# A change to a kernel

A Trainium2 kernel in Tile for eight cores. Each change is traced through the code before it is run; then its result is given, and at the end why.

## The inputs

From the reference program:

~~~python
kernel_name = 'mk_macaron_d1_jaxref_r8_4bf8b1'
~~~

The reference program's inputs, by name, type and shape, before any split over the cores:

~~~text
L0_attn_x: bfloat16 [4, 512, 256]
L0_attn_Wq: bfloat16 [256, 256]
L0_attn_bq: bfloat16 [256]
L0_attn_Wk: bfloat16 [256, 256]
L0_attn_bk: bfloat16 [256]
L0_attn_Wv: bfloat16 [256, 256]
L0_attn_bv: bfloat16 [256]
L0_attn_Wo: bfloat16 [256, 256]
L0_attn_bo: bfloat16 [256]
L0_ffn_Wg: bfloat16 [8, 256, 256]
L0_ffn_Wu: bfloat16 [8, 256, 256]
L0_ffn_Wd: bfloat16 [8, 256, 256]
L0_ffn_Wr: bfloat16 [256, 8]
L0_ffn_temperature: bfloat16 [1]
~~~

## The kernel

This version passes the check below.

~~~python
import numpy as np
import concourse.bass as bass
import concourse.tile as tile
from concourse import mybir
from concourse.libnrt import (
    TRN2_NUM_CORES_PER_NODE,
    PhysicalAddress,
    get_dma_mask_from_physical,
    logical_to_physical_core_id,
)
from concourse.masks import make_identity
BF = mybir.dt.bfloat16
F32 = mybir.dt.float32
ALU = mybir.AluOpType
ACT = mybir.ActivationFunctionType
AX = mybir.AxisListType
POOL = mybir.EngineType.Pool
P = 128
D = 256
E = 8
F = 256
H = 16
HD = 16
LN_EPS = 1e-5
G_CENTER = float(1.0 / np.e)
G_LOWER = float(0.5 - np.log(4.0 / 3.0))
G_UPPER = 0.5
CHIP = list(range(8))
LNEXP = "natural_log_exp_and_others"
SILU = "silu_and_others"
BIG = 1e30
SC = float(1.0 / np.sqrt(HD))
def input_shard_spec():
    return {
        "L0_attn_x": (("core_a", "core_b"), "hbm", None),
        "L0_attn_Wq": ("hbm", None),
        "L0_attn_Wk": ("hbm", None),
        "L0_attn_Wv": ("hbm", None),
        "L0_attn_bq": ("hbm",),
        "L0_attn_bk": ("hbm",),
        "L0_attn_bv": ("hbm",),
    }
def _route(arm, rank):
    lg = arm.logical - arm.logical % 8 + rank
    slot = arm.node_id_4
    dst = logical_to_physical_core_id(lg % TRN2_NUM_CORES_PER_NODE, slot & 1, trn_type="TRN2")
    pa = PhysicalAddress.from_phys(dst)
    mask = get_dma_mask_from_physical(arm.pa.phys, dst)
    return pa, mask
def _phys_tables_equal():
    n = TRN2_NUM_CORES_PER_NODE
    a = [logical_to_physical_core_id(i, 0, trn_type="TRN2") for i in range(n)]
    b = [logical_to_physical_core_id(i, 1, trn_type="TRN2") for i in range(n)]
    return a == b
def _n_engines(mask):
    return bin(mask).count("1")
def kernel(tc: tile.TileContext, ins: dict, outs: list) -> None:
    nc = tc.nc
    n_arms = TRN2_NUM_CORES_PER_NODE if _phys_tables_equal() else 4 * TRN2_NUM_CORES_PER_NODE
    with (
        tc.sbuf_pool(name="const", bufs=1) as cp,
        tc.sbuf_pool(name="work", bufs=2) as wp,
        tc.psum_pool(name="ps", bufs=4) as pp,
    ):
        xall = [cp.tile([P, 2, 2, P], BF, name=f"xall{b}") for b in range(2)]
        xc = [cp.tile([P, 2, P], BF, name=f"xc{b}") for b in range(2)]
        gath = [cp.tile([P, 8, D], BF, name=f"gath{b}") for b in range(2)]
        shared = [t[:] for t in xall + xc + gath]
        with tc.collective(replica_groups=[CHIP], shared_outs=shared, sems=7) as cc:
            with tc.manual_schedule(engines={mybir.EngineType.PE}):
                Kernel(tc, ins, outs[0], n_arms, cp, wp, pp, xall, xc, gath, cc).run()
class Kernel:
    def __init__(self, tc, ins, out, n_arms, cp, wp, pp, xall, xc, gath, cc):
        self.tc, self.nc, self.ins, self.out, self.n_arms = tc, tc.nc, ins, out, n_arms
        self.cp, self.wp, self.pp = cp, wp, pp
        self.xall, self.xc, self.gath, self.cc = xall, xc, gath, cc
        self.n_routers = 0
        self.chain = None
    def s_slot(self, shape, dt=F32):
        return self.pp.tile(shape, dt, name="s", tag="s", bufs=4)
    def t_slot(self, shape, dt=F32):
        return self.pp.tile(shape, dt, name="t", tag="t", bufs=3)
    def c_slot(self, shape, dt=F32):
        return self.pp.tile(shape, dt, name="c", tag="c", bufs=1)
    def mm(self, o, l, r, start, stop=True):
        self.nc.tensor.matmul(o, l, r, start=start, stop=stop, skip_group_check=True)
    def warm(self, n, cols=512):
        if n:
            w = self.t_slot([P, 512])
            for _ in range(n):
                self.mm(w[:, 0:cols], self.ones[:, 0:P], self.ones[:, 0:cols], True)
    def order(self, ins, after):
        if after is not None:
            self.tc.add_manual_dep(
                ins.ins,
                after.ins.name,
                mybir.DependencyInfo(mybir.DependencyClass.NoSync, mybir.DependencyReason.DATA),
                reason="engine order",
            )
    def table(self, name, after=None):
        self.order(self.nc.scalar.preload_act_table_set(name), after)
    def setup(self):
        nc, cp, ins = self.nc, self.cp, self.ins
        xa = self.xa = cp.tile([P, 2, D], BF, name="xa")
        nc.sync.dma_start(out=xa[:], in_=ins["L0_attn_x"][0].rearrange("(n p) d -> p n d", p=P))
        wr = self.wr = cp.tile([P, 2, E], BF, name="wr")
        nc.scalar.dma_start(out=wr[:], in_=ins["L0_ffn_Wr"][:, :].rearrange("(c p) e -> p c e", p=P))
        temp = self.temp = cp.tile([P, 1], BF, name="temp")
        nc.scalar.dma_start(out=temp[:], in_=ins["L0_ffn_temperature"][:].unsqueeze(0).broadcast_to([P, 1]))
        ones = self.ones = cp.tile([P, 512], BF, name="ones")
        nc.vector.memset(ones[:], 1.0)
        eps = self.eps = cp.tile([P, 1], F32, name="eps")
        nc.vector.memset(eps[:], LN_EPS)
        half = self.half = cp.tile([P, 1], F32, name="half")
        nc.vector.memset(half[:], -0.5)
        self.table(LNEXP)
        dbias = self.dbias = cp.tile([P, 1], F32, name="dbias")
        nc.vector.memset(dbias[:], (0.5 - G_CENTER) / 0.6)
        ident = self.ident = cp.tile([P, P], BF, name="ident")
        make_identity(nc, ident[:])
        self.fbvs = [cp.tile([P, nb, 14], F32, name=f"fbv{nb}{i}") for i, nb in enumerate((2, 2))]
        for t in self.fbvs:
            for i in range(6):
                nc.gpsimd.memset(t[:, :, 8 + i : 9 + i], -1.0 - i)
        wg = self.wg = cp.tile([P, E, 2, F], BF, name="wg")
        wu = self.wu = cp.tile([P, E, 2, F], BF, name="wu")
        wd = self.wd = cp.tile([P, E, 2, D], BF, name="wd")
        src = {
            "g": (wg, ins["L0_ffn_Wg"][:, :, :].rearrange("e (c p) f -> p e c f", p=P)),
            "u": (wu, ins["L0_ffn_Wu"][:, :, :].rearrange("e (c p) f -> p e c f", p=P)),
            "d": (wd, ins["L0_ffn_Wd"][:, :, :].rearrange("e (c p) f -> p e c f", p=P)),
        }
        def load(k, p):
            t, a = src[k]
            for e in (2 * p, 2 * p + 1):
                nc.sync.dma_start(out=t[:, e], in_=a[:, e])
        for p in range(2):
            load("g", p)
            load("u", p)
        self.bqk = cp.tile([P, 2, 8, 32], BF, name="bqk")
        nc.gpsimd.memset(self.bqk[:], 0.0)
        nc.gpsimd.memset(self.bqk[0:1, 1, :, HD : HD + 1], 1.0)
        self.bo = cp.tile([P, D], BF, name="bo")
        nc.gpsimd.memset(self.bo[:], 0.0)
        for i, k in enumerate("qk"):
            nc.gpsimd.dma_start(
                out=self.bqk[0:1, i, :, 0:HD], in_=ins[f"L0_attn_b{k}"][:].rearrange("(h d) -> h d", d=HD).unsqueeze(0)
            )
        self.boT = cp.tile([P, 2], BF, name="boT")
        nc.gpsimd.dma_start(out=self.boT[:], in_=ins["L0_attn_bo"][:].rearrange("(c p) -> p c", p=P))
        nc.gpsimd.dma_start(out=self.bo[0:1, :], in_=ins["L0_attn_bo"][:].unsqueeze(0))
        self.bvT = cp.tile([P, 1], BF, name="bvT")
        nc.gpsimd.dma_start(out=self.bvT[:], in_=ins["L0_attn_bv"][:].unsqueeze(1))
        self.wraw = {}
        for p in range(2, 4):
            load("g", p)
            load("u", p)
        for k in "qkv":
            w = cp.tile([P, D], BF, name=f"wraw_{k}")
            nc.sync.dma_start(out=w[:], in_=ins[f"L0_attn_W{k}"][:, :])
            self.wraw[k] = w
        w = self.wraw["o"] = cp.tile([P, 2, D], BF, name="wraw_o")
        nc.sync.dma_start(out=w[:], in_=ins["L0_attn_Wo"][:, :].rearrange("(c p) i -> p c i", p=P))
        for p in range(4):
            load("d", p)
        self.pid_sp = nc.sync.snap(nc.sync.partition_id())
    def setup_late(self):
        nc, cp = self.nc, self.cp
        self.negq = cp.tile([P, 2, P], BF, name="negq")
        self.cap = cp.tile([P, 2, P], BF, name="cap")
        for t, sgn, keep, fill in ((self.negq, 1, 0.0, -BIG), (self.cap, -1, BIG, 0.0)):
            nc.gpsimd.memset(t[:], keep)
            nc.gpsimd.affine_select(
                out=t[:],
                in_=t[:],
                pattern=[[0, 2], [-sgn, P]],
                compare_op=ALU.is_ge,
                fill=fill,
                base=0,
                channel_multiplier=sgn,
            )
        self.va = cp.tile([P, 4, 8, HD + 1], BF, name="va")
        nc.gpsimd.memset(self.va[:, :, :, HD : HD + 1], 1.0)
        self.ex = [cp.tile([P, n, 4, 32], BF, name=f"ex{i}") for i, n in enumerate((1, 1, 2, 2, 2))]
        for t in self.ex:
            nc.gpsimd.memset(t[:], 0.0)
        self.wqk = cp.tile([P, 2, 2, 8, 32], BF, name="wqk")
        nc.gpsimd.memset(self.wqk[:], 0.0)
    def ln_stats(self, src, mv):
        st = self.wp.tile([P, 6], F32, name="st")
        self.nc.vector.bn_stats(st[:], src)
        return lambda: self.nc.vector.bn_aggr(mv, st[:])
    def ln_rstd(self, mv, rs):
        nc = self.nc
        lv = self.wp.tile([P, 1], F32, name="lv")
        nc.scalar.activation(lv[:], mv[:, 1:2], ACT.Ln, bias=self.eps[:], scale=1.0)
        self.last_exp = nc.scalar.activation(rs, lv[:], ACT.Exp, scale=-0.5)
    def ln_rstd_pool(self, mv, rs):
        nc = self.nc
        lv = self.wp.tile([P, 1], F32, name="lv")
        nc.gpsimd.tensor_tensor(lv[:], mv[:, 1:2], self.eps[:], ALU.add)
        nc.gpsimd.tensor_tensor(rs, lv[:], self.half[:], ALU.pow)
    def ln_norm(self, src, mv, rs):
        xn = self.wp.tile([P, D], BF, name="xn")
        self.nc.vector.tensor_scalar(xn[:], src, mv[:, 0:1], rs, ALU.subtract, ALU.mult)
        return xn
    def ln_b(self, xn, xnT):
        self.ln_t(xn, xnT)()
    def ln_t(self, xn, xnT, slot=None, copy=None):
        nc = self.nc
        pt = (slot or self.t_slot)([P, 2 * P], BF)
        for c in range(2):
            nc.tensor.transpose(pt[:, c * P : (c + 1) * P], xn[:, c * P : (c + 1) * P], self.ident[:])
        return lambda: (copy or nc.vector.tensor_copy)(xnT, pt[:])
    def router(self, lgs, mv, rs):
        nc = self.nc
        nb = 2
        k = f"_{self.n_routers}"
        fbv = self.fbvs[self.n_routers]
        self.n_routers += 1
        def tile(shape, name, dt=F32):
            return self.cp.tile(shape, dt, name=name + k)
        t = tile([P, nb, E], "t_lg")
        rsi = tile([P, nb], "rsi")
        for b in range(nb):
            nc.vector.scalar_tensor_tensor(t[:, b, :], self.sneg[:], mv[:, b, 0:1], lgs[b](), ALU.mult, ALU.add)
            yield
        nc.vector.tensor_scalar(rsi[:], rs[:], self.invt[:], None, ALU.mult)
        yield
        th = tile([P, nb, E], "th")
        for b in range(nb):
            nc.scalar.activation(th[:, b, :], t[:, b, :], ACT.Tanh, scale=rsi[:, b : b + 1])
        dist = tile([P, nb, E], "dist")
        nc.scalar.activation(dist[:], th[:], ACT.Abs, bias=self.dbias[:], scale=0.5 / 0.6)
        nc.scalar.activation(dist[:], dist[:], ACT.Tanh)
        yield
        zone = tile([P, nb, E], "zone")
        nc.vector.tensor_scalar(zone[:], th[:], 2.0 * G_LOWER - 1.0, None, ALU.is_ge)
        nc.vector.scalar_tensor_tensor(zone[:], th[:], 2.0 * G_UPPER - 1.0, zone[:], ALU.is_le, ALU.mult)
        fb = fbv[:, :, 0:8]
        ex = tile([P, nb, E], "ex")
        nc.vector.tensor_scalar(ex[:], dist[:], 1.0, None, ALU.add)
        nc.vector.reciprocal(ex[:], ex[:])
        nc.vector.tensor_scalar(fb, ex[:], 2.0, -1.0, ALU.mult, ALU.add)
        yield
        rep = tile([P, nb, 8], "rep")
        hit = tile([P, nb, 14], "hit")
        nc.vector.tensor_tensor(ex[:], fb, fb, ALU.mult)
        for b in range(nb):
            nc.vector.max(rep[:, b, :], fb[:, b, :])
        nc.vector.tensor_tensor(ex[:], ex[:], fb, ALU.mult)
        two = tile([P, nb], "two")
        nc.vector.tensor_tensor(two[:], rep[:, :, 0], rep[:, :, 1], ALU.add)
        nc.vector.tensor_copy(rep[:, :, 2:8], fbv[:, :, 8:14])
        wz = tile([P, nb, E], "wz")
        ws = tile([P, nb], "ws")
        nc.vector.tensor_tensor(wz[:], ex[:], zone[:], ALU.mult)
        for b in range(nb):
            nc.vector.match_replace(hit[:, b, :], rep[:, b, :], fbv[:, b, :], -9.0)
        nc.vector.tensor_reduce(ws[:], wz[:], AX.X, ALU.add)
        sel = tile([P, nb, E], "sel")
        nc.vector.scalar_tensor_tensor(sel[:], hit[:, :, 0:8], -8.0, fb, ALU.is_lt, ALU.mult)
        none = tile([P, nb], "none")
        nc.vector.tensor_scalar(none[:], ws[:], 1e-8, None, ALU.is_lt)
        nc.vector.scalar_tensor_tensor(two[:], ws[:], 1e-8, two[:], ALU.is_lt, ALU.mult)
        for b in range(nb):
            nc.vector.scalar_tensor_tensor(
                wz[:, b, :], sel[:, b, :], none[:, b : b + 1], wz[:, b, :], ALU.mult, ALU.add
            )
        nc.vector.tensor_tensor(ws[:], ws[:], two[:], ALU.add)
        nc.vector.tensor_scalar(ws[:], ws[:], 1e-8, 2.0, ALU.max, ALU.mult)
        nc.vector.reciprocal(ws[:], ws[:])
        wt = tile([P, nb, E], "wt", BF)
        self.chain = nc.vector.tensor_tensor(wt[:], wz[:], ws[:].unsqueeze(2).broadcast_to([P, nb, E]), ALU.mult)
        yield wt
    def spread(self, wt, wb, b, i):
        nc = self.nc
        for g in range(2):
            pw = self.s_slot([P, 4, P])
            for e in range(4):
                nc.tensor.matmul(
                    pw[:, e, :],
                    wt[:, i, 4 * g + e : 4 * g + e + 1].broadcast_to([P, P]),
                    self.ident[:],
                    start=True,
                    stop=True,
                )
            nc.scalar.copy(wb[:, b, 4 * g : 4 * g + 4, :], pw[:])
    def gate_up(self, p, b, xnT, spare=False):
        self.gate_up_mm(p, b, xnT, spare)()
    def gate_up_mm(self, p, b, xnT, spare=False, mid=None):
        nc = self.nc
        g = self.s_slot([P, 2, 2, P])
        u = (self.c_slot if spare else self.t_slot)([P, 2, 2, P])
        for ps, w in ((g, self.wg), (u, self.wu)):
            if ps is u and mid:
                mid()
            for e in range(2):
                for fc in range(2):
                    for c in range(2):
                        self.mm(
                            ps[:, e, fc, :], w[:, 2 * p + e, c, fc * P : (fc + 1) * P], xnT[:, c, :], c == 0, c == 1
                        )
        def rest():
            sg = self.wp.tile([P, 2, 2, P], BF, name="sg", bufs=3)
            self.last_silu = nc.scalar.activation(sg[:], g[:], ACT.Silu)
            h = self.wp.tile([P, 2, 2, P], BF, name="h", bufs=8)
            self.order(nc.vector.tensor_tensor(h[:], u[:], sg[:], ALU.mult), self.chain)
            self.hs[p, b] = h
        return rest
    def weigh(self, p, b, wb, eng):
        hw = self.wp.tile([P, 2, 2, P], BF, name="hw", bufs=8)
        eng.tensor_tensor(
            hw[:],
            self.hs[p, b][:],
            wb[:, b, 2 * p : 2 * p + 2, :].unsqueeze(2).broadcast_to([P, 2, 2, P]),
            ALU.mult,
        )
        self.hs[p, b] = hw
    def down(self, p, b, y, first, last):
        hw = self.hs[p, b]
        for e in range(2):
            for fc in range(2):
                self.mm(
                    y[:],
                    hw[:, e, fc, :],
                    self.wd[:, 2 * p + e, fc, :],
                    first and e == 0 and fc == 0,
                    last and e == 1 and fc == 1,
                )
    def downs(self, b, res=None):
        y = self.c_slot([P, D]) if b == 0 else self.s_slot([P, D])
        if res is not None:
            self.mm(y[:], self.ident[:], res, True, False)
        for p in range(4):
            self.down(p, b, y, res is None and p == 0, p == 3)
        return y
    def weighs(self, b, wb):
        for p in range(4):
            self.weigh(p, b, wb, self.nc.gpsimd if p == 2 else self.nc.vector)
    def attn_weights(self):
        nc, cp = self.nc, self.cp
        self.wv = cp.tile([P, 2, P], BF, name="wv")
        pb = self.s_slot([P, 4])
        for i in range(2):
            for ch in range(2):
                w = self.bqk[:, i, 4 * ch : 4 * ch + 4, :].rearrange("p h r -> p (h r)")
                self.mm(pb[:, 2 * i + ch : 2 * i + ch + 1], w, self.ones[:, 0:1], i == 0 and ch == 0)
        self.bT = cp.tile([P, 4], F32, name="bT")
        nc.vector.tensor_copy(self.bT[:], pb[:])
        self.bvf = cp.tile([P, 1], F32, name="bvf")
        nc.vector.tensor_copy(self.bvf[:], self.bvT[:])
        pt = self.s_slot([P, 3, 2, P], BF)
        for i, k in enumerate("qkv"):
            for c in range(2):
                nc.tensor.transpose(pt[:, i, c, :], self.wraw[k][:, c * P : (c + 1) * P], self.ident[:])
        def copies():
            for i in range(2):
                nc.scalar.copy(self.wqk[:, i, :, :, 0:HD], pt[:, i].rearrange("p c (h d) -> p c h d", d=HD))
            nc.scalar.copy(self.wv[:], pt[:, 2])
        return copies
    def out_weights(self):
        nc, cp = self.nc, self.cp
        self.wo = cp.tile([P, 2, D], BF, name="wo")
        self.wor = cp.tile([P, 2, 2, E], BF, name="wor")
        pt = self.s_slot([P, 2, 2, P], BF)
        pw = self.s_slot([P, 2, E])
        for c in range(2):
            for oc in range(2):
                nc.tensor.transpose(pt[:, c, oc, :], self.wraw["o"][:, oc, c * P : (c + 1) * P], self.ident[:])
        for c in range(2):
            for oc in range(2):
                self.mm(pw[:, c, :], self.wraw["o"][:, oc, c * P : (c + 1) * P], self.wr[:, oc, :], c == 0 and oc == 0)
        nc.scalar.copy(self.wo[:], pt[:].rearrange("p c o t -> p c (o t)"))
        nc.vector.tensor_copy(self.wor[:, 0], pw[:])
        nc.vector.tensor_tensor(self.wor[:, 1], pw[:], self.wor[:, 0], ALU.subtract)
    def qkv(self, b):
        nc = self.nc
        x = self.xall[b]
        ps = [self.s_slot([P, 2, 2, P]) for _ in range(2)]
        for i in (1, 0):
            for ch in range(2):
                for c in range(2):
                    w = self.wqk[:, i, c, 4 * ch : 4 * ch + 4, :].rearrange("p h r -> p (h r)")
                    self.mm(ps[i][:, ch], w, x[:, :, c, :], c == 0, c == 1)
        for ch in range(2):
            nc.vector.tensor_scalar(self.kT[:, ch, b:4:2, :], ps[1][:, ch], self.bT[:, 2 + ch : 3 + ch], None, ALU.add)
            nc.scalar.activation(
                self.qT[:, ch, b:4:2, :], ps[0][:, ch], ACT.Identity, bias=self.bT[:, ch : ch + 1], scale=1.0
            )
        v = self.s_slot([P, 2, P])
        for n in range(2):
            for c in range(2):
                self.mm(v[:, n, :], x[:, n, c, :], self.wv[:, c, :], n == 0 and c == 0, c == 1)
        nc.scalar.copy(self.va[:, b:4:2, :, 0:HD], v[:].rearrange("p n (h d) -> p n h d", d=HD))
    GROUPS = (("x", 0), ("x", 1), ("y", 0), ("y", 1), ("z", None))
    def parts(self, g):
        kind, ch = self.GROUPS[g]
        if kind == "x":
            return [(ch, 3, 0, 4)]
        if kind == "y":
            return [(ch, 2, 0, 3), (ch, 0, 3, 1)]
        return [(0, 1, 0, 2), (1, 1, 2, 2)]
    def diagonal(self, g, tile):
        kind = self.GROUPS[g][0]
        return tile[:, 3:4, :] if kind == "x" else tile[:, 2:4, :] if kind == "y" else tile[:, 1:4:2, :]
    def scores(self, g, half):
        nc = self.nc
        tiles = []
        for j in (2 * half, 2 * half + 1):
            t = self.s_slot([P, 4, P])
            if j % 2 < 1:
                self.fill(t)
            d = self.diagonal(g, t)
            self.mm(d, self.ident[:], self.negq[:, 0 : d.shape[1], :], True)
            tiles.append((j, t))
        todo = []
        for i in range(len(self.parts(g))):
            for j, t in tiles:
                ch, qb, col, nk = self.parts(g)[i]
                r = slice(32 * j, 32 * j + 32)
                todo.append((t[:, col : col + nk, :], self.qT[r, ch, qb, :], self.kT[r, ch, 0:nk, :], False))
        def maxima():
            for j, t in tiles:
                ps = self.parts(g)
                if self.GROUPS[g][0] == "z":
                    nc.vector.tensor_reduce(
                        self.ex[g][:, :, j, HD],
                        t[:].rearrange("p (a k) t -> p a (k t)", a=2),
                        AX.X,
                        ALU.max,
                        negate=True,
                    )
                else:
                    for i, (ch, qb, col, nk) in enumerate(ps):
                        nc.vector.tensor_reduce(
                            self.ex[g][:, i, j, HD : HD + 1],
                            t[:, col : col + nk, :].rearrange("p k t -> p (k t)"),
                            AX.X,
                            ALU.max,
                            negate=True,
                        )
        return todo, maxima
    def shift(self, g):
        nc = self.nc
        ps = self.parts(g)
        t = (self.s_slot if g == 4 else self.t_slot)([P, len(ps), P])
        for i, (ch, qb, _, _) in enumerate(ps):
            self.mm(t[:, i, :], self.ident[:], self.qT[:, ch, qb, :], i == 0)
        for i in range(len(ps)):
            self.mm(t[:, i, :], self.ex[g][:, i].rearrange("p j k -> p (j k)"), self.ident[:], False)
        q = self.cp.tile([P, len(ps), P], BF, name=f"qs{g}")
        (nc.vector.tensor_copy if g == 4 else nc.scalar.copy)(q[:], t[:])
        self.qs[g] = q
    def fill(self, t):
        self.mm(t[:].rearrange("p k t -> p (k t)"), self.ones[:, 0:P], self.ones[:], True)
    def probs(self, g, half, last, spare):
        nc = self.nc
        tiles = [(2 * half, self.t_slot([P, 4, P]))]
        tiles.append((2 * half + 1, (self.s_slot if spare else self.t_slot)([P, 4, P])))
        for _ in range(last if not spare else min(last, 1)):
            self.fill(tiles[0][1])
        todo = []
        for i, (ch, qb, col, nk) in enumerate(self.parts(g)):
            for kb in range(nk):
                for j, t in tiles:
                    r = slice(32 * j, 32 * j + 32)
                    todo.append((t[:, col + kb, :], self.kT[r, ch, kb, :], self.qs[g][r, i, :], i == 0 and kb == 0))
        def exps():
            pts = []
            for j, t in tiles:
                pT = self.wp.tile([P, 4, P], BF, name="pT", bufs=8)
                self.last_exp = nc.scalar.activation(pT[:], t[:], ACT.Exp, scale=SC)
                d = self.diagonal(g, pT)
                if last:
                    nc.vector.tensor_tensor(d, d, self.cap[:, 0 : d.shape[1], :], ALU.min)
                else:
                    nc.gpsimd.affine_select(
                        out=d,
                        in_=d,
                        pattern=[[0, d.shape[1]], [1, P]],
                        compare_op=ALU.is_ge,
                        fill=0.0,
                        base=0,
                        channel_multiplier=-1,
                    )
                pts.append((j, pT))
            def pv():
                for j, pT in pts:
                    for i, (ch, qb, col, nk) in enumerate(self.parts(g)):
                        h = 4 * ch + j
                        kind = self.GROUPS[g][0]
                        for kb in range(nk):
                            key = (kind, i if kind == "y" else 0)
                            if kind not in self.ctx:
                                slot = self.s_slot if kind == "y" else self.c_slot
                                self.ctx[kind] = slot([P, 2 if kind == "y" else 1, 8, HD + 1])
                                start = True
                            else:
                                start = False
                            self.mm(
                                self.ctx[kind][:, key[1], h, :], pT[:, col + kb, :], self.va[:, kb, h, :], start
                            )
            return pv
        return todo, exps
    def normalise(self, kind):
        nc = self.nc
        ctx = self.ctx[kind]
        n = 2 if kind == "y" else 1
        rz = self.cp.tile([P, n, 8], F32, name=f"rz{kind}")
        nc.vector.reciprocal(rz[:], ctx[:, :, :, HD])
        cx = self.cp.tile([P, n, 8, HD], BF, name=f"cx{kind}")
        nc.vector.tensor_tensor(
            cx[:], ctx[:, :, :, 0:HD], rz[:].unsqueeze(3).broadcast_to([P, n, 8, HD]), ALU.mult
        )
        return cx
    def ctx_T(self, cx, i, pt, n):
        self.nc.tensor.transpose(pt[:, n, :], cx[:, i].rearrange("p h d -> p (h d)"), self.ident[:])
    def issue(self, *lists):
        for k in range(max([len(x) for x in lists], default=0)):
            for x in lists:
                for o, l, r, start in x[2 * k : 2 * k + 2]:
                    self.mm(o, l, r, start)
    def swap(self, dst, src, sem):
        cc = self.cc
        for arm in self.tc.SwitchCoreId([POOL], n=self.n_arms):
            p = arm.logical % 2
            pa, mask = _route(arm, (arm.logical % 8) ^ 1)
            cc.remote_dma(dst(p), src(p), remote_sem=sem, pid=pa.pnc, routing_id=pa.rid, dma_engine_mask=mask)
            cc.wait_inc(sem, _n_engines(mask), acquire=[dst(1 - p)])
    def gather(self, b, sems):
        nc, cc, g = self.nc, self.cc, self.gath[b]
        n = P // len(sems)
        for arm in self.tc.SwitchCoreId([POOL], n=self.n_arms):
            rank = arm.logical % 8
            if rank:
                pa, mask = _route(arm, 0)
                for i, sem in enumerate(sems):
                    q = slice(i * n, i * n + n)
                    cc.remote_dma(
                        g[q, rank], g[q, 0], remote_sem=sem, pid=pa.pnc, routing_id=pa.rid, dma_engine_mask=mask
                    )
            else:
                total = 0
                for r in range(1, 8):
                    dst = logical_to_physical_core_id(
                        (arm.logical + r) % TRN2_NUM_CORES_PER_NODE, arm.node_id_4 & 1, trn_type="TRN2"
                    )
                    total += _n_engines(get_dma_mask_from_physical(dst, arm.pa.phys))
                for i, sem in enumerate(sems):
                    cc.wait_inc(sem, total, acquire=[g[i * n : i * n + n, 1:8]])
        o = self.out[:, :, :].rearrange("b (h n p) d -> p (b h) n d", p=P, h=2)
        with self.tc.If(self.pid_sp == 0):
            for i in range(len(sems)):
                q = slice(i * n, i * n + n)
                nc.sync.dma_start(out=o[q, :, b, :], in_=g[q])
    def run(self):
        nc, cp, wp = self.nc, self.cp, self.wp
        self.setup()
        sem = self.cc.sems
        xa, ident = self.xa, self.ident
        xaT = cp.tile([P, 2, 2, P], BF, name="xaT")
        mv1 = cp.tile([P, 2, 2], F32, name="mv1")
        rs1 = cp.tile([P, 2], F32, name="rs1")
        xnT1 = [cp.tile([P, 2, P], BF, name=f"xnT1{b}") for b in range(2)]
        flat = lambda t: t[:].rearrange("p c t -> p (c t)")
        front = self.tc.manual_schedule(engines={mybir.EngineType.DVE, mybir.EngineType.Activation})
        with front:
            par = nc.vector.snap(nc.vector.partition_id() % 2)
            self.own = {n: nc.vector.snap(par * n) for n in (P, D)}
            self.oth = {n: nc.vector.snap((1 - par) * n) for n in (P, D)}
            self.warm(4)
            pt = self.s_slot([P, 2, 2, P], BF)
            for n in range(2):
                for c in range(2):
                    nc.tensor.transpose(pt[:, n, c, :], xa[:, n, c * P : (c + 1) * P], ident[:])
            self.warm(1)
            self.warm(1)
            sp = self.c_slot([P, E])
            for c in range(2):
                self.mm(sp[:], self.ones[:, 0:P], self.wr[:, c, :], c == 0, c == 1)
            for b in range(2):
                self.ln_stats(xa[:, b, :], mv1[:, b])()
                self.ln_rstd(mv1[:, b], rs1[:, b : b + 1])
            self.table(SILU)
            xn = [self.ln_norm(xa[:, 0, :], mv1[:, 0], rs1[:, 0:1])]
            nc.vector.tensor_copy(xaT[:], pt[:])
            invt = self.invt = cp.tile([P, 1], F32, name="invt")
            nc.vector.tensor_scalar(invt[:], self.temp[:], 2.0, None, ALU.mult)
            sneg = self.sneg = cp.tile([P, E], F32, name="sneg")
            nc.vector.tensor_scalar(sneg[:], sp[:], -1.0, None, ALU.mult)
            nc.vector.reciprocal(invt[:], invt[:])
            self.ln_b(xn[0], flat(xnT1[0]))
            lgp = self.s_slot([P, 2, E])
            for n in range(2):
                for c in range(2):
                    self.mm(lgp[:, n, :], xaT[:, n, c, :], self.wr[:, c, :], n == 0 and c == 0)
            self.warm(1, 256)
            xn.append(self.ln_norm(xa[:, 1, :], mv1[:, 1], rs1[:, 1:2]))
            r = self.router([lambda: lgp[:, 0, :], lambda: lgp[:, 1, :]], mv1, rs1)
            for _ in range(3):
                next(r)
            rest = self.gate_up_mm(0, 0, xnT1[0], mid=lambda: self.ln_b(xn[1], flat(xnT1[1])))
            next(r)
            next(r)
            self.hs = {}
            rest()
            self.gate_up(0, 1, xnT1[1])
            wt1 = next(r)
        self.setup_late()
        wb1 = cp.tile([P, 2, E, P], BF, name="wb1")
        x1 = cp.tile([P, 2, D], F32, name="x1")
        mv2 = cp.tile([P, 2, 2], F32, name="mv2")
        rs2 = cp.tile([P, 2], F32, name="rs2")
        self.qT = cp.tile([P, 2, 4, P], BF, name="qT")
        self.kT = cp.tile([P, 2, 4, P], BF, name="kT")
        xn = [None, None]
        pool, dve = nc.gpsimd, nc.vector
        def finish(b):
            y = self.downs(b, xa[:, b, :])
            with self.tc.high_priority():
                self.ln_stats(y[:], mv2[:, b])()
                nc.scalar.copy(x1[:, b, :], y[:])
                self.ln_rstd(mv2[:, b], rs2[:, b : b + 1])
                xn[b] = self.ln_norm(x1[:, b, :], mv2[:, b], rs2[:, b : b + 1])
        self.gate_up(1, 0, xnT1[0])
        self.gate_up(1, 1, xnT1[1], spare=True)
        self.gate_up(2, 0, xnT1[0])
        self.gate_up(2, 1, xnT1[1])
        self.spread(wt1, wb1, 0, 0)
        self.weigh(0, 0, wb1, dve)
        self.weigh(1, 0, wb1, dve)
        self.weigh(2, 0, wb1, dve)
        self.gate_up(3, 0, xnT1[0])
        self.spread(wt1, wb1, 1, 1)
        self.weigh(0, 1, wb1, pool)
        self.weigh(1, 1, wb1, pool)
        self.weigh(2, 1, wb1, pool)
        self.attn_weights()()
        self.weigh(3, 0, wb1, dve)
        self.gate_up(3, 1, xnT1[1])
        self.out_weights()
        self.table(LNEXP, self.last_silu)
        self.weigh(3, 1, wb1, dve)
        finish(0)
        finish(1)
        for b in range(2):
            if b:
                self.warm(3)
            self.ln_b(xn[b], self.xall[b][:].rearrange("p h c t -> p (h c t)")[:, bass.ds(self.own[D], D)])
            x = self.xall[b]
            self.swap(lambda p: x[:, p], lambda p: x[:, p], sem[b])
        self.qkv(0)
        self.qkv(1)
        xlT = [cp.tile([P, 2, 2, P], BF, name=f"xlT{b}") for b in range(2)]
        hl = [cp.tile([P, 2, D], BF, name=f"hl{b}") for b in range(2)]
        for b in range(2):
            nc.gpsimd.tensor_copy(hl[b][:, 0, :], x1[:, b, :])
            nc.gpsimd.tensor_tensor(hl[b][:, 1, :], x1[:, b, :], hl[b][:, 0, :], ALU.subtract)
        def halves(b):
            pt = self.t_slot([P, 2, 2, P], BF)
            for i in range(2):
                for c in range(2):
                    nc.tensor.transpose(pt[:, i, c, :], hl[b][:, i, c * P : (c + 1) * P], ident[:])
            nc.scalar.copy(xlT[b][:], pt[:])
        self.qs, self.ctx = {}, {}
        LEAD = 4
        s_steps = [(g, h) for g in range(5) for h in (0, 1)]
        t_steps = [(g, h) for g in range(5) for h in (1, 0)]
        xs = {}
        x2 = cp.tile([P, 2, D], F32, name="x2")
        mv3 = cp.tile([P, 2, 2], F32, name="mv3")
        rs3 = cp.tile([P, 2], F32, name="rs3")
        xnT3 = [cp.tile([P, 2, P], BF, name=f"xnT3{b}") for b in range(2)]
        give = [cp.tile([P, P], BF, name=f"give{b}") for b in range(2)]
        wb3 = cp.tile([P, 2, E, P], BF, name="wb3")
        lg3 = []
        def trade(b, both):
            nc.vector.tensor_scalar(give[b][:], both[:, bass.ds(self.oth[P], P)], self.bvf[:], None, ALU.add)
            nc.vector.tensor_scalar(
                self.xc[b][:].rearrange("p c t -> p (c t)")[:, bass.ds(self.own[P], P)],
                both[:, bass.ds(self.own[P], P)],
                self.bvf[:],
                None,
                ALU.add,
            )
            self.swap(lambda p: self.xc[b][:, p], lambda p: give[b][:], sem[2 + b])
        def out_pre(b):
            po = self.s_slot([P, D])
            self.mm(po[:], self.ones[:, 0:P], self.bo[:], True, False)
            for i in range(2):
                self.mm(po[:], ident[:], hl[b][:, i, :], False, False)
            return po
        def out_proj(b, po):
            for c in range(2):
                self.mm(po[:], self.xc[b][:, c], self.wo[:, c], False, c == 1)
        def logits(b):
            if b == 0:
                lg3.append(self.c_slot([P, 2, E]))
            lg = lg3[0][:, b, :]
            for c in range(2):
                self.mm(lg, self.boT[:, c : c + 1].broadcast_to([P, P]), self.wr[:, c, :], b == 0 and c == 0, False)
                for i in range(2):
                    self.mm(lg, xlT[b][:, i, c, :], self.wr[:, c, :], False, False)
            for c in range(2):
                for i in range(2):
                    self.mm(lg, self.xc[b][:, c], self.wor[:, i, c], False, c == 1 and i == 1)
        pv = {}
        LAG = 2
        for i in range(-LEAD, 10):
            a = self.scores(*s_steps[i + LEAD]) if i + LEAD < 10 else None
            if -3 <= i < -1:
                halves(i + 3)
            if i % 2 and -1 <= i < 7:
                self.shift((i + 1) // 2)
            t = self.probs(*t_steps[i], 2 * (i >= 6), 6 <= i < 8) if i >= 0 else None
            self.issue(*([a[0]] if a else []), *([t[0]] if t else []))
            if a:
                a[1]()
            if i == 7:
                self.shift(4)
            if t:
                pv[i] = t[1]()
            for k in range(10):
                if k in pv and k <= (i - LAG if i < 8 else i - 1):
                    pv.pop(k)()
                    if k == 3:
                        xs["x"] = self.normalise("x")
                    if k == 7:
                        xs["y"] = self.normalise("y")
        ptb = self.s_slot([P, 2, P], BF)
        self.ctx_T(xs["x"], 0, ptb, 1)
        pty = self.s_slot([P, 2, P], BF)
        self.ctx_T(xs["y"], 1, pty, 0)
        self.ctx_T(xs["y"], 0, pty, 1)
        trade(0, pty[:].rearrange("p n t -> p (n t)"))
        pv.pop(9)()
        po = [out_pre(0)]
        xs["z"] = self.normalise("z")
        self.ctx_T(xs["z"], 0, ptb, 0)
        self.warm(1)
        trade(1, ptb[:].rearrange("p n t -> p (n t)"))
        with self.tc.manual_schedule(engines={mybir.EngineType.DVE, mybir.EngineType.Activation}):
            r = self.router([lambda: lg3[0][:, 0, :], lambda: lg3[0][:, 1, :]], mv3, rs3)
            out_proj(0, po[0])
            self.ln_stats(po[0][:], mv3[:, 0])()
            nc.scalar.copy(x2[:, 0, :], po[0][:])
            self.ln_rstd(mv3[:, 0], rs3[:, 0:1])
            self.table(SILU)
            logits(0)
            next(r)
            xn = [self.ln_norm(x2[:, 0, :], mv3[:, 0], rs3[:, 0:1])]
            po.append(out_pre(1))
            self.warm(1)
            out_proj(1, po[1])
            self.warm(1)
            self.ln_stats(po[1][:], mv3[:, 1])()
            nc.scalar.copy(x2[:, 1, :], po[1][:])
            self.ln_rstd_pool(mv3[:, 1], rs3[:, 1:2])
            self.ln_b(xn[0], flat(xnT3[0]))
            logits(1)
            rest = self.gate_up_mm(0, 0, xnT3[0])
            next(r)
            next(r)
            xn.append(self.ln_norm(x2[:, 1, :], mv3[:, 1], rs3[:, 1:2]))
            next(r)
            rest1 = self.gate_up_mm(1, 0, xnT3[0])
            copy = self.ln_t(xn[1], flat(xnT3[1]), self.c_slot, nc.scalar.copy)
            next(r)
            self.chain = None
            rest()
            rest1()
            copy()
            wt = next(r)
        for p in range(2, 4):
            self.gate_up(p, 0, xnT3[0], spare=p == 3)
        self.gate_up(0, 1, xnT3[1])
        self.gate_up(1, 1, xnT3[1])
        self.spread(wt, wb3, 0, 0)
        self.weighs(0, wb3)
        self.gate_up(2, 1, xnT3[1])
        self.spread(wt, wb3, 1, 1)
        self.gate_up(3, 1, xnT3[1])
        self.weighs(1, wb3)
        y = self.downs(0)
        nc.vector.tensor_tensor(self.gath[0][:, 0, :], y[:], x2[:, 0, :], ALU.add)
        self.gather(0, sem[4:5])
        y = self.downs(1)
        nc.vector.tensor_tensor(self.gath[1][:, 0, :], y[:], x2[:, 1, :], ALU.add)
        self.gather(1, sem[5:7])
~~~

## The check

Each version is built for the chip and then run in the instruction-level simulator with its race detector on. The run must end, and the outputs must be finite and agree with the reference within bounds. A version can fail by a data race, a semaphore race, a deadlock, NaN or inf, wrong values, a read of memory that it has not written, or a refusal by the build. The simulator fills memory that was never written with NaN and refuses most reads of bytes that still belong to an earlier tile. Tile gives a tile its slot at its first write; tiles of one tag take their slots in the order in which the code first writes them, while other ready work may be reordered; a deadlock over slots is found when the kernel is built.

## Change 1, to the kernel above

~~~diff
--- before.py
+++ after.py
@@ -118,6 +118,8 @@
         nc.vector.memset(dbias[:], (0.5 - G_CENTER) / 0.6)
         ident = self.ident = cp.tile([P, P], BF, name="ident")
         make_identity(nc, ident[:])
+        self.wts = [cp.tile([P, 2, 4, 32], BF, name=f"wts{i}") for i in range(2)]
+        self.row = cp.tile([P, 2, P], BF, name="row")
         self.fbvs = [cp.tile([P, nb, 14], F32, name=f"fbv{nb}{i}") for i, nb in enumerate((2, 2))]
         for t in self.fbvs:
             for i in range(6):
@@ -184,6 +186,14 @@
         self.ex = [cp.tile([P, n, 4, 32], BF, name=f"ex{i}") for i, n in enumerate((1, 1, 2, 2, 2))]
         for t in self.ex:
             nc.gpsimd.memset(t[:], 0.0)
+        for t in self.wts:
+            nc.gpsimd.memset(t[:], 0.0)
+        for r in range(2):
+            for j in range(4):
+                nc.vector.tensor_copy(
+                    self.row[32 * j : 32 * j + 32, r, :],
+                    self.ident[32 * j : 32 * j + 32, 32 * j + r : 32 * j + r + 1].broadcast_to([32, P]),
+                )
         self.wqk = cp.tile([P, 2, 2, 8, 32], BF, name="wqk")
         nc.gpsimd.memset(self.wqk[:], 0.0)
     def ln_stats(self, src, mv):
@@ -270,22 +280,31 @@
         nc.vector.tensor_tensor(ws[:], ws[:], two[:], ALU.add)
         nc.vector.tensor_scalar(ws[:], ws[:], 1e-8, 2.0, ALU.max, ALU.mult)
         nc.vector.reciprocal(ws[:], ws[:])
-        wt = tile([P, nb, E], "wt", BF)
-        self.chain = nc.vector.tensor_tensor(wt[:], wz[:], ws[:].unsqueeze(2).broadcast_to([P, nb, E]), ALU.mult)
+        wt = self.wts[self.n_routers - 1]
+        for b in range(nb):
+            self.chain = nc.vector.tensor_scalar(
+                wt[:, b, :, 0:2].rearrange("p j r -> p r j"),
+                wz[:, b, :].rearrange("p (r j) -> p r j", j=4),
+                ws[:, b : b + 1],
+                None,
+                ALU.mult,
+            )
         yield wt
-    def spread(self, wt, wb, b, i):
-        nc = self.nc
-        for g in range(2):
+    def flip(self, wt, b):
+        nc = self.nc
+        pt = self.s_slot([P, P], BF)
+        nc.tensor.transpose(pt[:], wt[:, b].rearrange("p j k -> p (j k)"), self.ident[:])
+        wT = self.wp.tile([P, P], BF, name="wT")
+        nc.scalar.copy(wT[:], pt[:])
+        return wT
+    def spread(self, wT, wb, b):
+        nc = self.nc
+        for r in range(2):
             pw = self.s_slot([P, 4, P])
-            for e in range(4):
-                nc.tensor.matmul(
-                    pw[:, e, :],
-                    wt[:, i, 4 * g + e : 4 * g + e + 1].broadcast_to([P, P]),
-                    self.ident[:],
-                    start=True,
-                    stop=True,
-                )
-            nc.scalar.copy(wb[:, b, 4 * g : 4 * g + 4, :], pw[:])
+            for j in range(4):
+                q = slice(32 * j, 32 * j + 32)
+                self.mm(pw[:, j, :], self.row[q, r, :], wT[q, :], j == 0)
+            nc.scalar.copy(wb[:, b, 4 * r : 4 * r + 4, :], pw[:])
     def gate_up(self, p, b, xnT, spare=False):
         self.gate_up_mm(p, b, xnT, spare)()
     def gate_up_mm(self, p, b, xnT, spare=False, mid=None):
@@ -627,12 +646,13 @@
         self.gate_up(1, 1, xnT1[1], spare=True)
         self.gate_up(2, 0, xnT1[0])
         self.gate_up(2, 1, xnT1[1])
-        self.spread(wt1, wb1, 0, 0)
+        wT = [self.flip(wt1, b) for b in range(2)]
+        self.spread(wT[0], wb1, 0)
         self.weigh(0, 0, wb1, dve)
         self.weigh(1, 0, wb1, dve)
         self.weigh(2, 0, wb1, dve)
         self.gate_up(3, 0, xnT1[0])
-        self.spread(wt1, wb1, 1, 1)
+        self.spread(wT[1], wb1, 1)
         self.weigh(0, 1, wb1, pool)
         self.weigh(1, 1, wb1, pool)
         self.weigh(2, 1, wb1, pool)
@@ -776,10 +796,11 @@
             self.gate_up(p, 0, xnT3[0], spare=p == 3)
         self.gate_up(0, 1, xnT3[1])
         self.gate_up(1, 1, xnT3[1])
-        self.spread(wt, wb3, 0, 0)
+        wT = [self.flip(wt, b) for b in range(2)]
+        self.gate_up(2, 1, xnT3[1])
+        self.spread(wT[0], wb3, 0)
         self.weighs(0, wb3)
-        self.gate_up(2, 1, xnT3[1])
-        self.spread(wt, wb3, 1, 1)
+        self.spread(wT[1], wb3, 1)
         self.gate_up(3, 1, xnT3[1])
         self.weighs(1, wb3)
         y = self.downs(0)
~~~

### Trace

1. The diff, hunk by hunk.
 - `setup`: new const tiles `wts[0..1]` [P,2,4,32] BF (512 B per partition each) and `row` [P,2,P] BF (512 B).
 - `setup_late`: GpSimd memsets of both `wts`; eight VectorE copies into `row` from `ident`.
 - `router`: the final product becomes two `tensor_scalar` writes into `wts[n_routers-1][:, b, :, 0:2]`; `self.chain` is the second.
 - `spread` splits into `flip` (transpose into an `s` slot, ScalarE copy to work tile `wT`, bufs 2) and a new `spread` (four K=32 matmuls per `s` slot, `start` only at j==0).
 - `run`, first FFN: two flips, then the spreads. Second FFN: two flips, `gate_up(2, 1)` moved ahead of the spreads.

2. Space. `wts` and `row` add 1536 B and `wT` adds 2 × 256 B; `wt_0`/`wt_1` go away. Growth is about 2 KiB per partition, so no sum is needed.

3. Index algebra of the new weight layout. `wz[:, b, :].rearrange("p (r j) -> p r j", j=4)` gives expert 4r+j, stored at `wt[:, b, j, r]`. After the transpose, partition 32j+r of `wT` holds the weight of expert 4r+j along tokens. `row[32j+k, r, :]` is `ident[32j+k, 32j+r]`, which is 1 only for k=r. So `pw[:, j, :]` becomes row 32j+r, copied to `wb[:, b, 4r+j]`. For r=0, j=0 that is expert 0; r=1, j=0 expert 4; r=1, j=3 expert 7. The mapping agrees with what `weigh` reads as `2 * p : 2 * p + 2`.

4. Operand legality. The `row` copies read and write partitions starting at 32j, both BF in SBUF. The router's `tensor_scalar` has one tensor input and an fp32 `[P,1]` scalar from `ws`. The transpose output is BF into a BF PSUM tile with unit step, read by ScalarE. `self.row[q, r, :]` and `wT[q, :]` start at the same 32j, as `qT[r, ...]` and `kT[r, ...]` do in `scores`. Each is closed by its operands.

5. Who writes the whole of `wts` before the transpose? The router writes only `0:2` of each 32, so columns 2:32 depend on the memset. Is the memset ahead of the router? In `run`, `wt1 = next(r)` stands inside `with front:`; the next statement after that block is `self.setup_late()`. Router 0 therefore writes `wts[0][:, b, :, 0:2]` first, and `nc.gpsimd.memset(t[:], 0.0)` for t=`wts[0]` is traced afterwards over the whole tile.

6. What does the ordering make of that? Tile tracks write-after-write on a tile, so the memset waits for the VectorE writes and the transpose in `flip(wt1, b)` waits for the memset. No unordered access and no NaN arises; instead the transpose reads all zeros. `wT[0]`, `wT[1]`, `wb1` and every `hw` of the first FFN are then 0. `finish(b)` yields `xa` alone from `downs(b, xa[:, b, :])`: the first FFN is lost. That is a finite wrong value on every schedule. Router 1 writes `wts[1]` long after its memset, so the second FFN keeps its weights.

7. Slots. `flip` takes one `s` slot each, read by one ScalarE copy; four slots exist and each flip closes before its spread uses `wT`. Two `wT` buffers serve two flips, and the second FFN's flips reuse them long after the first spreads. In the second FFN, `gate_up(2, 1)` sits before the spreads; its `s` and `t` slots are released by `Silu` and the multiply, neither of which needs `wb3`. `hs` holds eight `h` buffers; b=0 uses four and b=1 reaches p=2 before `weighs(0, wb3)`, seven in total. That closes within 8.

8. PSUM banks of the new `spread`. `pw` is [P,4,P] F32: 4 × 128 × 4 = 2048 B, exactly one bank, all four quadrants. For r=0 the matmuls are
 - j=0: operands on partitions 0-31, output columns 0-127;
 - j=1: operands on 32-63, columns 128-255;
 - j=2: 64-95, columns 256-383;
 - j=3: 96-127, columns 384-511.
 
 The r=1 trip repeats this in another slot.

9. Flags: only j==0 has `start`. It clears the bits of the bank; j=1..3 hit clear bits at disjoint columns and overwrite. If writes stay in order, values are right. The flag use closes.

10. Do those four run at the same time? K=32 at distinct start partitions puts each in its own row group, that is four row tiles. The Trainium skill's TensorE page says matmuls in distinct row groups run concurrently, starts about 4 ns apart. Each streams 128 columns, at least 53 ns, so j=0 is still writing when j=1 begins. In-order completion does not separate the writes in time.

11. May they share a bank? The Trainium skill's PSUM page says different row tiles may not access the same PSUM bank at once, that software must synchronise them, and that at 4 or more columns the case raises `PSUM_COLLISION`. Here there are 128 columns. Tile adds only queue order between two TensorE instructions, which does not keep row tiles apart.

12. Does the old code meet the same case? In `scores` and `probs` each j has its own tile: `tiles.append((j, t))`, so one bank sees only one 32-row tile. The other writers there (`fill`, `ident` against `negq`) use all 128 rows. `attn_weights`, `qkv`, `downs` and the old `spread` contract over 128 partitions. The new `spread` is the only place where different row tiles share a bank, with no wait between them.

13. Weighing. Two faults stand. The bank conflict is first met at `self.spread(wT[0], wb1, 0)`, during the run, on back-to-back TensorE instructions. The erased `wts[0]` is certain as well, but shows only when outputs are compared at the end. With a race detector on, the conflict of row tiles in one bank comes first; if it does not count two TensorE writes, the result is wrong values. The forecast is a failure, with the PSUM bank conflict ahead of the lost first-FFN weights.

Verdict before the run: it fails with a data race (chance of passing: 3 in 100).

### Result

The version failed with a data race.

~~~text
concourse.bass_interp.WorkerRaceCondition: Worker process crashed during simulation: 1 (exit code 1), 2 (exit code 1), 3 (exit code 1), 4 (exit code 1), 5 (exit code 1), 6 (exit code 1), 7 (exit code 1), 8 (exit code 1)
Worker 1 raised bass_rust.PsumBankConflict: PSUM bank conflict (core 0): PE WRITE(s_488) and the earlier PE WRITE(s_488) both use PSUM bank 4, partitions 0-31, and nothing orders them: the earlier instruction is PE instruction #240 and engine PE is only synchronized with PE instructions through #236. PSUM collision: two Tensor Engine matmuls from different row tiles (stationary operands at SBUF partitions 0 and 32, tiling mode 32x128) write the same PSUM bank quadrant (partitions 0-127 and 0-127) without ordering. The PE array runs different row tiles of one tiling mode concurrently; on trn2 t [cut]
Prior Instruction I-489 :  PE Matmult wait:S[Activation_88]>=15 out=[dt.float32@s_488_set:[[512, 128], [1, 128]]] in=[dt.bfloat16@wT_482_set:[[128, 32], [1, 128]], dt.bfloat16@row_136_set:[[256, 32], [1, 128]]] start_tensor_calc=True stop_tensor_calc=True tile_size=(32, 128) tile_position=(0, 0) ldweights=False  layer=timed_kernel
Current Instruction I-490 :  PE Matmult out=[dt.float32@s_488_set+128:[[512, 128], [1, 128]]] in=[dt.bfloat16@wT_482_set+4096:[[128, 32], [1, 128]], dt.bfloat16@row_136_set+8192:[[256, 32], [1, 128]]] start_tensor_calc=False stop_tensor_calc=True tile_size=(32, 128) tile_position=(32, 0) ldweights=False  layer=timed_kernel
Prior Instruction Traceback:
File "kernel.py", line 71, in kernel
Kernel(tc, ins, outs[0], n_arms, cp, wp, pp, xall, xc, gath, cc).run()
File "kernel.py", line 650, in run
self.spread(wT[0], wb1, 0)
File "kernel.py", line 306, in spread
self.mm(pw[:, j, :], self.row[q, r, :], wT[q, :], j == 0)
~~~

## Trying a fix

Step 11 found it: I-489 and I-490 are j=0 and j=1 of `spread`, row tiles 0 and 32, both in `s_488`, bank 4. Each j needs its own slot. Steps 5 and 6 found the hidden fault: the `wts` memset must precede router 0.

~~~diff
--- before.py
+++ after.py
@@ -120,4 +120,6 @@
         make_identity(nc, ident[:])
         self.wts = [cp.tile([P, 2, 4, 32], BF, name=f"wts{i}") for i in range(2)]
+        for t in self.wts:
+            nc.gpsimd.memset(t[:], 0.0)
         self.row = cp.tile([P, 2, P], BF, name="row")
         self.fbvs = [cp.tile([P, nb, 14], F32, name=f"fbv{nb}{i}") for i, nb in enumerate((2, 2))]
@@ -187,6 +189,4 @@
         for t in self.ex:
             nc.gpsimd.memset(t[:], 0.0)
-        for t in self.wts:
-            nc.gpsimd.memset(t[:], 0.0)
         for r in range(2):
             for j in range(4):
@@ -300,10 +300,11 @@
     def spread(self, wT, wb, b):
         nc = self.nc
+        pw = [self.s_slot([P, 2, P]) for _ in range(4)]
         for r in range(2):
-            pw = self.s_slot([P, 4, P])
             for j in range(4):
                 q = slice(32 * j, 32 * j + 32)
-                self.mm(pw[:, j, :], self.row[q, r, :], wT[q, :], j == 0)
-            nc.scalar.copy(wb[:, b, 4 * r : 4 * r + 4, :], pw[:])
+                self.mm(pw[j][:, r, :], self.row[q, r, :], wT[q, :], r == 0)
+        for j in range(4):
+            nc.scalar.copy(wb[:, b, j:8:4, :], pw[j][:])
     def gate_up(self, p, b, xnT, spare=False):
         self.gate_up_mm(p, b, xnT, spare)()
~~~

Each bank now sees one row tile until its ScalarE copy frees the slot; r=1 finds clear bits and overwrites. `j:8:4` lands experts j and j+4. The memset precedes the router's writes, so the first FFN keeps its weights. The new risk is that a spread holds all four `s` slots, but earlier holders drain through `Silu` and copies needing no later matmul. That risk is small. Chance of passing: 88 in 100.

The patched version passed the check.

The run confirms the new `spread` and the moved memset together; the moved memset alone is not proven, and the patched version was not run on a chip. The patch cures the conflict and keeps the K=32 matmuls. It leaves each slot half filled: a spread takes four `s` slots and four ScalarE copies instead of two of each. "Each j needs its own slot" is too strong: a real wait between row tiles would also do.

## Why change 1 failed

The rule is in the message and on the Trainium skill's PSUM page: different row tiles may not access one bank at the same time, and software must synchronise them. Before the change, `spread` contracted over 128 partitions, so its four matmuls in one bank were one row tile and queue order was enough. A chip would be harmed too: the page measures error 1004 at 4 or more fp32 columns per matmul, and each matmul here writes 128.

The trace in hindsight. The forecast was right. Steps 8, 10 and 11 decided it, and the message settles step 13's doubt whether the detector counts two TensorE writes. Step 12's "only place" holds: `scores` and `probs` give each j its own tile, and the other matmuls contract over 128 partitions.

The second fault, steps 5 and 6, follows from the code, but the failing run stopped at the bank conflict before any outputs were compared, so it did not show. The patched version lacks it, because its memset of `wts` stands in `setup`, ahead of the router.

To carry over. When matmuls of one tiling mode work on different slices of the contraction partitions, check that each row tile writes a PSUM bank of its own or that a wait or an explicit drain separates the row tiles that write the same bank quadrant; disjoint columns and queue order do not protect a bank quadrant that they share. When a change adds a clear of a buffer, check that it is traced before the first write it must precede.
